# A change to a kernel

A Trainium2 kernel in Tile. Each change is traced through the code before it is run; then its result is given, and at the end why.

## The inputs

From the reference program:

~~~python
kernel_name = 'mk_seq_preln_d1_jaxref_r4_85541d'
_drawn_inputs = setup_inputs
def setup_inputs(seed: int=0):
    np.random.seed(seed)
    _w = jnp.asarray
    def _L0_attn_setup():
        import jax, jax.numpy as jnp
        import numpy as np
        B, T, D, H = (64, 128, 256, 256)
        key = jax.random.key(seed)
        k1, k2, k3 = jax.random.split(key, 3)
        scale = 0.02
        return {'x': jax.random.normal(k1, (B, T, D), dtype=jnp.float32), 'Wi': jax.random.normal(k2, (H, D), dtype=jnp.float32) * scale, 'bi': jnp.zeros((H,), dtype=jnp.float32), 'Wh': jax.random.normal(k3, (H, H), dtype=jnp.float32) * scale, 'bh': jnp.zeros((H,), dtype=jnp.float32)}
    _L0_attn_in = _L0_attn_setup()
    def _L0_ffn_setup():
        import jax, jax.numpy as jnp
        import numpy as np
        B, T, D = (4, 512, 256)
        H, DH, E, SEL = (8, 64, 5, 2)
        def _topk_mask(logits, k):
            _, idx = jax.lax.top_k(logits, k)
            return jnp.sum(jax.nn.one_hot(idx, logits.shape[-1], dtype=logits.dtype), axis=-2)
        key = jax.random.key(seed)
        ks = jax.random.split(key, 7)
        s = 0.02
        x = jax.random.normal(ks[0], (B, T, D), dtype=jnp.float32)
        Wq = jax.random.normal(ks[1], (D, H * DH), dtype=jnp.float32) * s
        Wk = jax.random.normal(ks[2], (D, H * DH), dtype=jnp.float32) * s
        Ws = jax.random.normal(ks[3], (D, H * E), dtype=jnp.float32) * s
        Wd = jax.random.normal(ks[4], (D, H * E), dtype=jnp.float32) * s
        Wv = jax.random.normal(ks[5], (E, D, DH), dtype=jnp.float32) * s
        Wo = jax.random.normal(ks[6], (E, DH, D), dtype=jnp.float32) * s
        return {'x': x, 'Wq': Wq, 'Wk': Wk, 'Ws': Ws, 'Wd': Wd, 'Wv': Wv, 'Wo': Wo}
    _L0_ffn_in = _L0_ffn_setup()
    _d = {'L0_attn_x': _L0_attn_in['x'], 'L0_attn_Wi': _L0_attn_in['Wi'], 'L0_attn_bi': _L0_attn_in['bi'], 'L0_attn_Wh': _L0_attn_in['Wh'], 'L0_attn_bh': _L0_attn_in['bh'], 'L0_ffn_Wq': _L0_ffn_in['Wq'], 'L0_ffn_Wk': _L0_ffn_in['Wk'], 'L0_ffn_Ws': _L0_ffn_in['Ws'], 'L0_ffn_Wd': _L0_ffn_in['Wd'], 'L0_ffn_Wv': _L0_ffn_in['Wv'], 'L0_ffn_Wo': _L0_ffn_in['Wo']}
    _x0 = _d['L0_attn_x']
    _d['L0_attn_x'] = jax.random.normal(jax.random.fold_in(jax.random.key(seed), 1), (2, 2048, 256), dtype=_x0.dtype)
    del _x0
    return _d
def setup_inputs(seed=0):
    import zlib
    import numpy as np
    out = dict(_drawn_inputs(seed))
    spreads = {'L0_attn_bi': (0.0, 0.1), 'L0_attn_bh': (0.0, 0.1)}
    factors = {'L0_ffn_Wq': 8.0,
     'L0_ffn_Wk': 8.0,
     'L0_ffn_Ws': 7.448,
     'L0_ffn_Wd': 5.795,
     'L0_ffn_Wv': 2.752,
     'L0_ffn_Wo': 2.773}
    for name, (base, spread) in spreads.items():
        noise = np.random.default_rng([zlib.crc32(name.encode()), seed]).standard_normal(out[name].shape)
        drawn = base * np.exp(spread * noise) if base else spread * noise
        out[name] = jnp.asarray(drawn.astype(out[name].dtype))
    for name, factor in factors.items():
        out[name] = (out[name] * factor).astype(out[name].dtype)
    return out
~~~

## The kernel

This version passes the check below. Parts that the changes do not touch are left out, as marked.

~~~python
from contextlib import ExitStack
import concourse.bass as bass
import concourse.tile as tile
from concourse import mybir
from concourse.masks import make_identity
from concourse._compat import with_exitstack
F32 = mybir.dt.float32
I32 = mybir.dt.int32
AF = mybir.ActivationFunctionType
ALU = mybir.AluOpType
AX = mybir.AxisListType
P = 128
EPS = 1e-5
PSUM = bass.MemoryType.PSUM
@with_exitstack
def pass_over(
    ctx: ExitStack,
    tc: tile.TileContext,
    x: bass.AP,
    WiT: bass.AP,
    bi: bass.AP,
    WhT: bass.AP,
# ... lines 23 to 27 left out
    Wv: bass.AP,
    Wo: bass.AP,
    out: bass.AP,
    again: bass.AP,
    slow: bool,
):
    nc = tc.nc
    tc_pool, mark = tc.tile_pool, "s" if slow else ""
    def tile_pool(name, **kw):
        return tc_pool(name=name + mark, **kw)
    B, T, D = x.shape
    E, _, DH = Wv.shape
    H = Wq.shape[1] // DH
    KC = D // P
    NCH = T // P
    NP = H // 2
    QB = 512
    NQ = T // QB
    QS = QB // P
    ED = E * DH
    HE = H * E
    SCALE = float(DH) ** -0.5
    const = ctx.enter_context(tile_pool(name="const", bufs=1))
    keep = ctx.enter_context(tile_pool(name="keep", bufs=1))
    early = ctx.enter_context(tile_pool(name="early", bufs=1))
    rw = ctx.enter_context(ExitStack())
    rconst = rw.enter_context(tile_pool(name="rconst", bufs=1))
    xt = []
    for c in range(NCH):
        t = rconst.tile([P, B, D], F32, tag=f"x{c}", name=f"x{c}")
        xt.append(t)
    dram = ctx.enter_context(tile_pool(name="dram", bufs=1, space=bass.MemoryType.DRAM))
    x1d = dram.tile([NCH, P, B, D], F32, name="x1d" + mark)
    yd = dram.tile([B, T // 512, P, 4, E, DH], F32, name="yd" + mark)
    xvd = dram.tile([B, NCH // 4, P, 4, DH, E], F32, name="xvd" + mark)
    def load_x(c):
        nc.sync.dma_start(
            out=xt[c], in_=x.rearrange("b (n s) d -> s n b d", s=NCH)[c]
        )
    load_x(0)
    wi = rconst.tile([P, KC, D], F32, name="wi")
    wh = rconst.tile([P, KC, D], F32, name="wh")
    bias = rconst.tile([P, 2, KC], F32, name="bias")
    bsum = rconst.tile([P, KC], F32, name="bsum")
# ... lines 72 to 76 left out
    ident = const.tile([P, P], F32, name="ident")
    make_identity(nc, ident)
    for c in range(1, NCH):
        load_x(c)
    wsd = const.tile([P, KC, 2 * HE], F32, name="wsd")
    nc.scalar.dma_start(out=wsd[:, :, 0:HE], in_=Ws.rearrange("(c p) g -> p c g", p=P))
    nc.scalar.dma_start(out=wsd[:, :, HE:], in_=Wd.rearrange("(c p) g -> p c g", p=P))
    wq = const.tile([P, KC, H * DH], F32, name="wq")
    wk = const.tile([P, KC, H * DH], F32, name="wk")
    wv = const.tile([P, KC, E, DH], F32, name="wv")
    wo = const.tile([P, (ED + P - 1) // P, D], F32, name="wo")
    nc.sync.dma_start(out=wq, in_=Wq.rearrange("(c p) h -> p c h", p=P))
    nc.sync.dma_start(out=wk, in_=Wk.rearrange("(c p) h -> p c h", p=P))
    for kc in range(KC):
        nc.sync.dma_start(
            out=wv[:, kc], in_=Wv[:, kc * P : (kc + 1) * P, :].rearrange("e p k -> p e k")
        )
    wo_rows = Wo.rearrange("e k d -> (e k) d")
    o_chunks = [(i, min(P, ED - i)) for i in range(0, ED, P)]
    nc.vector.memset(wo[:, len(o_chunks) - 1, :], 0.0)
    for i, (r0, n) in enumerate(o_chunks):
        nc.sync.dma_start(out=wo[0:n, i, :], in_=wo_rows[r0 : r0 + n, :])
    ones32 = const.tile([P, 32], F32, name="ones32")
    nc.vector.memset(ones32, 1.0)
    ramp = const.tile([P, E], F32, name="ramp")
    for e in range(E):
        nc.vector.memset(ramp[:, e : e + 1], float(e))
    xn2T = keep.tile([P, KC, B, T], F32, name="xn2T")
    gates_all = keep.tile([P, NCH, B, 2 * HE], F32, name="gates_all")
    ps_m = ctx.enter_context(tile_pool(name="ps_m", bufs=2, space=PSUM))
    def misc(shape, nm):
        return ps_m.tile(shape, F32, tag="m", name=nm)
    heads = [(b, h) for b in range(B) for h in range(H)]
    HC = NCH // 2
    k_of, q_of = {}, {}
    def keys(i, part):
        b, h = heads[i]
        if part == 0:
            k_of[i] = early.tile([P, HC, P], F32, tag="k", bufs=2, name=f"k{i}")
        pk = misc([P, HC // 2, P], f"pk{i}_{part}")
        c0 = part * HC
        xc = xn2T[:, :, b, :].rearrange("p k (c o n) -> p k c o n", o=2, n=P)
        for kc in range(KC):
            for o in range(2):
                for g in range(0, DH, 32):
                    at_col = o * DH + g
                    nc.tensor.matmul(
                        pk[at_col : at_col + 32],
                        lhsT=wk[:, kc, h * DH + g : h * DH + g + 32],
                        rhs=xc[:, kc, c0 // 2 : (c0 + HC) // 2, o, :],
                        start=kc == 0,
                        stop=kc == KC - 1,
                        tile_position=(0, at_col),
                    )
        nc.scalar.copy(k_of[i][:, c0 // 2 : (c0 + HC) // 2, :], pk)
    def queries(i, part):
        b, h = heads[i]
# ... lines 134 to 147 left out
        q = early.tile([P, QB], F32, tag="q", bufs=2, name=f"q{i}_{part}")
        qs = early.tile([P, QB], F32, tag="qs", bufs=2, name=f"qs{i}_{part}")
# ... lines 150 to 154 left out
    def stats(pool, mv, src, nm):
        st = pool.tile([P, 6], F32, tag="ln_st", name=f"st{nm}")
        nc.vector.bn_stats(st, src)
        nc.vector.bn_aggr(mv, st)
    def guess(pool, mv, n, nm):
        neg = pool.tile([P, n], F32, tag=f"ln_m{n}", name=f"m{nm}")
        nc.vector.tensor_scalar(neg, mv[:, :, 0], -1.0, None, ALU.mult)
        v = pool.tile([P, n], F32, tag=f"ln_v{n}", name=f"v{nm}")
        nc.vector.tensor_scalar(v, mv[:, :, 1], EPS, None, ALU.add)
        half = pool.tile([P, n], I32, tag=f"ln_i{n}", name=f"i{nm}")
        nc.vector.tensor_scalar(half, v.bitcast(I32), 1, None, ALU.logical_shift_right)
        y = pool.tile([P, n], I32, tag=f"ln_y{n}", name=f"y{nm}")
        nc.vector.tensor_scalar(y, half, -1.0, float(0x5F3759DF), ALU.mult, ALU.add)
        return neg, v, y.bitcast(F32)
    def newton(pool, v, y, n, steps, nm):
        for k in steps:
            a = pool.tile([P, n], F32, tag=f"ln_a{n}", name=f"a{nm}_{k}")
            nc.vector.scalar_tensor_tensor(a, y, -0.5, y, ALU.mult, ALU.mult)
            h = pool.tile([P, n], F32, tag=f"ln_h{n}", name=f"h{nm}_{k}")
            nc.vector.tensor_tensor(h, a, v, ALU.mult)
            z = pool.tile([P, n], F32, tag=f"ln_z{n}", name=f"z{nm}_{k}")
            nc.vector.scalar_tensor_tensor(z, h, 1.5, y, ALU.add, ALU.mult)
            y = z
        return y
    def scales(pool, mv, n, nm):
        neg, v, y = guess(pool, mv, n, nm)
        return neg, newton(pool, v, y, n, range(3), nm)
    def normalize(dst, src, neg, y, k, eng=nc.gpsimd):
        eng.tensor_scalar(
            dst, src, neg[:, k : k + 1], y[:, k : k + 1], ALU.add, ALU.mult
        )
    def choose(pool, b, c0, n, half, nm, logits):
# ... lines 187 to 190 left out
        rank = pool.tile([P, n, H, E], F32, tag="rank", bufs=1, name=f"rank{nm}")
# ... lines 192 to 195 left out
        if not half:
            sg = pool.tile([P, n, HE], F32, tag="sg", bufs=2, name=f"sg{nm}")
            nc.scalar.activation(sg, gl, AF.Tanh, scale=0.5)
        later = []
        for d in range(1, E):
            a = pool.tile([P, n, H, E - d], F32, tag=f"later{d}", bufs=1 + (1 < d < 4), name=f"lt{nm}_{d}")
            nc.vector.tensor_tensor(a, g0[:, :, :, d:E], g[:, :, :, 0 : E - d], ALU.is_gt)
            later.append(a)
        def count(d):
            lo, hi = rank[:, :, :, 0 : E - d], rank[:, :, :, d:E]
            nc.gpsimd.tensor_tensor(lo, lo, later[d - 1], ALU.add)
            nc.gpsimd.tensor_tensor(hi, hi, later[d - 1], ALU.subtract)
        def take():
            rank_ = rank.rearrange("p c h e -> p c (h e)")
            if half:
                nc.gpsimd.tensor_scalar(gl, rank_, 1.5, None, ALU.is_lt)
                return
            nc.gpsimd.tensor_scalar(sg, sg, 0.5, 0.5, ALU.mult, ALU.add)
            nc.gpsimd.tensor_scalar(rank_, rank_, 1.5, None, ALU.is_lt)
            nc.gpsimd.tensor_tensor(gl, rank_, sg, ALU.mult)
        return [lambda d=d: count(d) for d in range(1, E)] + [take]
    S = NCH
    NS = P
    NEWTON = 3
    rst = rw.enter_context(tile_pool(name="rst", bufs=1))
    xi = rst.tile([P, KC, S, B, NS], F32, name="xi")
    hs = rst.tile([P, KC, S, B, NS], F32, name="hs")
    ends = rst.tile([P, KC, B, NS + 1], F32, name="ends")
    ones = rst.tile([P, 1], F32, name="ones")
    nc.gpsimd.memset(ends, 0.0)
    nc.gpsimd.memset(ones, 1.0)
    with tile_pool(name="prep", bufs=3) as pp, tile_pool(
        name="lna", bufs=3
    ) as lnp, tile_pool(name="ps_xi", bufs=3, space=PSUM) as ps_xi, tile_pool(
        name="ps_t", bufs=3, space=PSUM
    ) as ps_t, tc.manual_schedule():
        norm_of, turned = {}, {}
        def measure(c0, n):
            mv = pp.tile([P, n * B, 2], F32, tag=f"mv{n}", name=f"mva{c0}")
            for c in range(c0, c0 + n):
                for b in range(B):
                    stats(lnp, mv[:, (c - c0) * B + b, :], xt[c][:, b, :], f"a{c}_{b}")
            neg, y = scales(lnp, mv, n * B, f"a{c0}")
            for c in range(c0, c0 + n):
                norm_of[c] = neg, y, (c - c0) * B
        def turn_in(c):
            neg, y, k = norm_of.pop(c)
            xn = pp.tile([P, B, D], F32, tag="xn", bufs=2, name=f"xn{c}")
            tp = ps_t.tile([P, KC, B, P], F32, tag="tp", name=f"tpa{c}")
            for b in range(B):
                normalize(xn[:, b, :], xt[c][:, b, :], neg, y, k + b)
                for kc in range(KC):
                    nc.tensor.transpose(tp[:, kc, b, :], xn[:, b, kc * P : (kc + 1) * P], ident)
            turned[c] = pp.tile([P, KC, B, P], F32, tag="xnT", bufs=2, name=f"xnT{c}")
            nc.scalar.copy(turned[c], tp)
        def project_in(c):
            xnT = turned.pop(c)
            for mc in range(KC):
                px = ps_xi.tile([P, B, P], F32, tag="px", name=f"px{c}_{mc}")
# ... lines 255 to 281 left out
    TOL = 4 * 2.0**-23
    GC = NCH // 2
    SKIP = 3
    sp = rw.enter_context(tile_pool(name="step", bufs=3))
    lnp = rw.enter_context(tile_pool(name="ln", bufs=2))
    ps_t = ctx.enter_context(ExitStack())
    pst = ps_t.enter_context(tile_pool(name="ps_tb", bufs=2, space=PSUM))
    mv2 = [sp.tile([P, GC, 2], F32, tag=f"mv{g}", bufs=1, name=f"mvb{g}") for g in range(2)]
    hv_of, root_of = {}, {}
    def step(nm, s, prev, h, ps_h):
        for b in range(B):
# ... lines 293 to 296 left out
            pre = sp.tile([P, KC, NS], F32, tag=f"pre{b}", name=f"pre{nm}_{s}_{b}")
            for mc in range(KC):
                ph = ps_h.tile([P, NS], F32, tag=f"ph{b}_{mc}", name=f"ph{nm}_{s}_{b}_{mc}")
# ... lines 300 to 309 left out
    def run(nm, from_zero, keep_states, ps_h, beside=None):
        prev = None if from_zero else (lambda kc, b: ends[:, kc, b, 0:NS])
        for s in range(SKIP if from_zero else 0, S):
# ... lines 313 to 316 left out
            else:
                h = sp.tile([P, KC, B, NS], F32, tag="h", name=f"h{nm}_{s}")
# ... lines 319 to 322 left out
    def turn_back(c, nm):
        tp = pst.tile([P, B, KC, P], F32, tag="tp", name=f"tpb{nm}{c}")
        for b in range(B):
            for kc in range(KC):
                nc.tensor.transpose(tp[:, b, kc, :], hs[:, kc, c, b, :], ident)
        hv_of[c] = sp.tile([P, B, D], F32, tag="hv", bufs=2, name=f"hv{nm}{c}")
        nc.scalar.copy(hv_of[c], tp.rearrange("p b c d -> p b (c d)"))
    def add_back(c, eng):
        eng.tensor_tensor(xt[c], xt[c], hv_of.pop(c), ALU.add)
        nc.sync.dma_start(out=x1d[c], in_=xt[c])
    def stats_back(c, nm):
        stats(lnp, mv2[c // GC][:, c % GC, :], xt[c][:, 0, :], f"b{nm}{c}")
    def roots(mv, n, nm, pool=lnp, split=False):
        ps = misc([P, 4, n], f"rt{nm}")
        m, v, z = ps[:, 0], ps[:, 1], (ps[:, 2], ps[:, 3])
        r = pool.tile([P, 6, n], F32, tag=f"root{n}", bufs=2 if pool is lnp else 1, name=f"root{nm}")
        half, a, i = r[:, 3], r[:, 4], r[:, 5].bitcast(I32)
# ... lines 340 to 365 left out
    def norm_back(c, nm, eng):
        neg, y, off = root_of[c // GC]
        xn = sp.tile([P, 2, D], F32, tag="xn2", bufs=GC // 2, name=f"xn2{nm}_{c}")
        for o in range(2):
            x1, k = xt[c + o][:, 0, :], c % GC + o
            if eng[o] is nc.scalar:
                nc.scalar.activation(
                    xn[:, o, :], x1, AF.Identity, bias=off[:, k : k + 1], scale=y[:, k : k + 1]
                )
            else:
                normalize(xn[:, o, :], x1, neg, y, k, eng[o])
        return xn
    def turn_norm(c, xn, nm):
        tp = pst.tile([P, KC, 2, P], F32, tag="tp", name=f"tpc{nm}{c}")
        for o in range(2):
            for kc in range(KC):
                nc.tensor.transpose(tp[:, kc, o, :], xn[:, o, kc * P : (kc + 1) * P], ident)
        nc.scalar.copy(
            xn2T[:, :, 0, c * P : (c + 2) * P], tp.rearrange("p k o n -> p k (o n)")
        )
# ... lines 386 to 406 left out
    def logits(c0):
        pg = pst.tile([P, B * D], F32, tag="tp", name=f"pgd{c0}")[:, : 4 * 2 * HE]
# ... lines 409 to 419 left out
    def compare():
        N = KC * B * NS
        off = sp.tile([P, KC, B, NS], F32, tag="off", bufs=1, name="off")
        nc.vector.tensor_tensor(off, hs[:, :, S - 1], ends[:, :, :, 1:], ALU.subtract)
        good = sp.tile([P, KC, B, NS], F32, tag="good", bufs=1, name="good")
        nc.vector.tensor_scalar(good, off, TOL, None, ALU.is_le)
        nc.vector.scalar_tensor_tensor(good, off, -TOL, good, ALU.is_ge, ALU.mult)
        count = sp.tile([P, 1], F32, tag="count", bufs=1, name="count")
        nc.vector.tensor_reduce(count, good.rearrange("p c b n -> p (c b n)"), AX.X, ALU.add)
        pc = misc([1, 1], "pc")
        nc.tensor.matmul(pc, lhsT=count, rhs=ones, start=True, stop=True)
        nc.vector.tensor_scalar(again, pc, float(P * N) - 0.5, None, ALU.is_lt)
    with tile_pool(name="ps_h", bufs=1, space=PSUM) as ps_h:
# ... lines 433 to 452 left out
    with tc.manual_schedule():
# ... lines 454 to 460 left out
        keys(0, 0)
        if not slow:
            compare()
        logits(4)
        for c in range(GC, S, 2):
            turn_norm(c, xn_of.pop(c), "d")
    ps_t.close()
    rw.close()
    U_T = NCH // 4
    LAG = U_T + 2
    RING = (LAG + 4, LAG + 3)
    big = ctx.enter_context(tile_pool(name="big", bufs=1))
    ap = ctx.enter_context(tile_pool(name="attn", bufs=2))
    four = ctx.enter_context(tile_pool(name="four", bufs=1))
    ps_o = ctx.enter_context(tile_pool(name="ps_o", bufs=1, space=PSUM))
    scores_only = ctx.enter_context(ExitStack())
    ps_s = scores_only.enter_context(tile_pool(name="ps_s", bufs=2, space=PSUM))
    units = [(i, n) for i in range(len(heads)) for n in range(NQ)]
    NT = len(units) * U_T
    v_of, xq_of, y_of = {}, {}, {}
    ring, m_of, mm_of, mx_of, top_of, o_of, den_of = {}, {}, {}, {}, {}, {}, {}
    def by_quarters(dst, b, c, w):
        for kc in range(KC):
            for g in range(0, P, 32):
                nc.tensor.matmul(
                    dst[g : g + 32],
                    lhsT=xn2T[:, kc, b, c * P + g : c * P + g + 32],
                    rhs=w[:, kc],
                    start=kc == 0,
                    stop=kc == KC - 1,
                    tile_position=(0, g),
                )
    def experts(b, c):
        pv = misc([P, E, DH], f"pv{b}_{c}")
        by_quarters(pv.rearrange("p e k -> p (e k)"), b, c, wv.rearrange("p c e k -> p c (e k)"))
        xw = ap.tile([P, DH, E], F32, tag="xw", bufs=2, name=f"xw{b}_{c}")
        nc.scalar.copy(xw, pv.rearrange("p e k -> p k e"))
        nc.sync.dma_start(out=xvd[b, c // 4, :, c % 4], in_=xw)
    def first_experts(c):
        part = c // 4
        if c % 4 == 0:
            tag = ("y", "y", "xq", "pro")[part]
            xq_of[0, part] = four.tile([P, 4, DH, E], F32, tag=tag, bufs=1 + (tag == "y"), name=f"xf{part}")
        xq = xq_of[0, part]
        pv = ps_o.tile([P, E, DH], F32, tag="d", name=f"pvf{c}") if c % 2 else misc([P, E, DH], f"pvf{c}")
        by_quarters(pv.rearrange("p e k -> p (e k)"), 0, c, wv.rearrange("p c e k -> p c (e k)"))
        nc.scalar.copy(xq[:, c % 4], pv.rearrange("p e k -> p k e"))
        if c % 4 == 3:
            nc.sync.dma_start(out=xvd[0, part], in_=xq)
    def fetch(i, part):
        xq = four.tile([P, 4, DH, E], F32, tag="xq", bufs=1, name=f"xq{i}_{part}")
        nc.sync.dma_start(out=xq, in_=xvd[heads[i][0], part])
        xq_of[i, part] = xq
    def mix(i, part):
        b, h = heads[i]
        if part == 0:
            v_of[i] = ap.tile([P, NCH, DH], F32, tag="v", name=f"v{i}")
        w = gates_all[:, 4 * part : 4 * part + 4, b, h * E : (h + 1) * E]
        wp = misc([P, 4, E], f"wp{i}_{part}")
        nc.vector.tensor_copy(wp, w)
        xq = xq_of[i, part]
        nc.vector.tensor_tensor(
            xq, xq, wp.unsqueeze(2).to_broadcast([P, 4, DH, E]), ALU.mult
        )
    def mix_sum(i, part):
        xq = xq_of.pop((i, part))
        nc.vector.tensor_reduce(v_of[i][:, 4 * part : 4 * part + 4, :], xq, AX.X, ALU.add)
    def scores(t):
        i, n = units[t // HC]
        c = t % HC
        ss = ps_s.tile([P, 2, QB], F32, tag="s", name=f"s{t}")
# ... lines 532 to 543 left out
    def stage(t, ss):
        p = ap.tile([P, 2, QB], F32, tag=f"p{t % 2}", bufs=RING[t % 2], name=f"p{t}")
        nc.scalar.copy(p, ss)
        ring[t] = p
    def largest(t, ss):
        u, c = t // HC, t % HC
        if c == 1:
            m_of[u] = ap.tile([P, 2, QB], F32, tag="mx", bufs=1, name=f"m{u}")
# ... lines 552 to 555 left out
        half = misc([P, QB], f"mh{u}")
        nc.vector.tensor_tensor(half, ss[:, 0, :], m[:, 0, :], ALU.max)
        nc.vector.tensor_tensor(m[:, 1, :], ss[:, 1, :], m[:, 1, :], ALU.max)
        mm_of[u] = ap.tile([P, QB], F32, tag="mm", bufs=1, name=f"mm{u}")
        nc.vector.tensor_tensor(mm_of[u], half, m[:, 1, :], ALU.max)
        m_of.pop(u)
    spare = {}
    def other(nm):
        return spare["pool"].tile([P, QB], F32, tag="z", name=nm)
    def turn_max(u):
        pm = misc([P, QS, P], f"pm{u}")
        mm = mm_of.pop(u)
        for s in range(QS):
            nc.tensor.transpose(pm[:, s, :], mm[:, s * P : (s + 1) * P], ident)
        mx_of[u] = (pm, ap.tile([P, QS], F32, tag="mq", name=f"mq{u}"))
    def reduce_max(u):
        pm, mq = mx_of[u]
        nc.vector.tensor_reduce(mq, pm, AX.X, ALU.max)
    def spread_max(u):
        _, mq = mx_of[u]
        if spare:
            pt = other(f"pt{u}_").rearrange("p (s q) -> p s q", q=P)
        else:
            pt = misc([P, QS, P], f"pt{u}")
        for s in range(QS):
            nc.tensor.transpose(pt[:, s, :], mq[:, s : s + 1].to_broadcast([P, P]), ident)
        pt = pt.rearrange("p s q -> p (s q)")
        if u in top_of:
            top_of[u] = (pt, top_of[u][1])
            return
        top_of[u] = (pt, ap.tile([P, QB], F32, tag="top", name=f"top{u}"))
        nc.scalar.copy(top_of[u][1], pt)
    def subtract(t, on_vector=False):
        u, c = t // HC, t % HC
        p = ring[t]
        on_vector |= c < 2
        eng, top = (nc.vector, top_of[u][0]) if on_vector else (nc.gpsimd, top_of[u][1])
        eng.tensor_tensor(p, p, top.unsqueeze(1).to_broadcast([P, 2, QB]), ALU.subtract)
    def exponential(t):
        nc.scalar.activation(ring[t], ring[t], AF.Exp)
    def products(t):
        u, c = t // HC, t % HC
        i, _ = units[u]
        if c == 0:
            o_of[u] = ps_o.tile([P, QB], F32, tag="o", name=f"o{u}")
        for o in range(2):
            for g in range(0, DH, 32):
                at_col = o * DH + g
                nc.tensor.matmul(
                    o_of[u][at_col : at_col + 32, :],
                    lhsT=v_of[i][:, 2 * c + o, g : g + 32],
                    rhs=ring[t][:, o, :],
                    start=c == 0,
                    stop=c == HC - 1,
                    tile_position=(0, at_col),
                )
    def fold(t):
        nc.gpsimd.dma_start(out=ring[t], in_=ring.pop(t + 1), accum_op=ALU.add)
    def sums(t, t1, first, last):
        u = t // HC
        if first:
            den_of[u] = ps_o.tile([P, QB], F32, tag="d", name=f"d{u}")
        for g in range(4):
            nc.tensor.matmul(
                den_of[u][32 * g : 32 * (g + 1), :],
                lhsT=ones32,
                rhs=ring[(t, t1)[g // 2]][:, g % 2, :],
                start=first,
                stop=last,
                tile_position=(0, 32 * g),
            )
        ring.pop(t)
        ring.pop(t1)
    def take(u):
        o = o_of.pop(u)
        os = ap.tile([P, QB], F32, tag="os", bufs=1, name=f"os{u}")
        nc.scalar.copy(os[0:DH, :], o[0:DH, :])
        nc.vector.tensor_tensor(os[0:DH, :], o[DH:P, :], os[0:DH, :], ALU.add)
        o_of["s", u] = os
    def take_sums(u):
        d, os = den_of.pop(u), o_of["s", u]
        nc.scalar.copy(os[DH:P, :], d[DH:P, :])
        nc.vector.tensor_tensor(os[DH:P, :], d[0:DH, :], os[DH:P, :], ALU.add)
    def weigh(u):
        i, n = units[u]
        b, h = heads[i]
        os = o_of.pop(("s", u))
        po = misc([P, QS, P], f"po{u}")
        for s in range(QS):
            nc.tensor.transpose(po[:, s, :], os[:, s * P : (s + 1) * P], ident)
        den = ap.tile([P, QS], F32, tag="den", name=f"den{u}")
        nc.vector.tensor_reduce(
            den, po.rearrange("p s (g r) -> p s g r", r=32)[:, :, 2:4, 0], AX.X, ALU.add
        )
        rec = po[:, :, DH + 1 : DH + 2]
        nc.vector.reciprocal(rec, den.unsqueeze(2))
        mask = gates_all[:, n * QS : (n + 1) * QS, b, HE + h * E : HE + (h + 1) * E]
        mr = ap.tile([P, QS, E], F32, tag="mr", name=f"mr{u}")
        nc.vector.tensor_tensor(mr, rec.to_broadcast([P, QS, E]), mask, ALU.mult)
        return po, mr
    def masked(dst, po, mr, s, n):
        nc.vector.tensor_tensor(
            dst,
            po[:, s : s + n, 0:DH].unsqueeze(2).to_broadcast([P, n, E, DH]),
            mr[:, s : s + n].unsqueeze(3).to_broadcast([P, n, E, DH]),
            ALU.mult,
        )
    def close(u):
        i, n = units[u]
        b, h = heads[i]
        po, mr = weigh(u)
        pr = four.tile([P, QS, E, DH], F32, tag="pro", bufs=1, name=f"pro{u}")
        masked(pr, po, mr, 0, QS)
        o_of["p", u] = pr
    def fetch_y(u):
        i, n = units[u]
        b, _ = heads[i]
        y_of[b, n] = four.tile([P, QS, E, DH], F32, tag="y", bufs=2, name=f"y{b}_{n}")
        nc.sync.dma_start(out=y_of[b, n], in_=yd[b, n])
    def close_last(u, outs):
        i, n = units[u]
        b, _ = heads[i]
        po, mr = weigh(u)
        y = y_of[b, n]
        pr = four.tile([P, QS, E, DH], F32, tag="pro", bufs=1, name=f"pro{u}")
        def ready(s):
            masked(pr[:, s : s + 1], po, mr, s, 1)
            nc.vector.tensor_tensor(y[:, s], y[:, s], pr[:, s], ALU.add)
        ready(0)
        project_out(*outs[0])
        ready(1)
        project_out(*outs[1], True)
        for s in range(QS):
            turn_out(*outs[2 + s])
            if s + 2 < QS:
                ready(s + 2)
            if s:
                project_out(*outs[1 + s], s % 2 == 0)
        project_out(*outs[-1], True)
    def gather(u):
        i, n = units[u]
        b, h = heads[i]
        pr = o_of.pop(("p", u))
        if h == 0:
            nc.sync.dma_start(out=yd[b, n], in_=pr)
        elif h < H - 1:
            nc.gpsimd.dma_start(out=yd[b, n], in_=pr, accum_op=ALU.add)
        else:
            y = y_of[b, n]
            nc.gpsimd.tensor_tensor(y, y, pr, ALU.add)
    yT_of = {"n": 0}
    yT_all = [big.tile([P, len(o_chunks), P], F32, name=f"yT{k}") for k in range(2)]
    for yT in yT_all:
        nc.gpsimd.memset(yT[:, len(o_chunks) - 1, :], 0.0)
    def turn_out(b, c):
        yf = y_of[b, c // QS][:, c % QS].rearrange("p e k -> p (e k)")
        py = other(f"py{b}_{c}")[:, : len(o_chunks) * P] if spare else misc([P, len(o_chunks) * P], f"py{b}_{c}")
        py = py.rearrange("p (k n) -> p k n", n=P)
        for k, (r0, m) in enumerate(o_chunks):
            nc.tensor.transpose(py[0:m, k, :], yf[:, r0 : r0 + m], ident)
        yT = yT_all[yT_of["n"] % 2]
        yT_of["n"] += 1
        full = sum(m == P for _, m in o_chunks)
        nc.scalar.copy(yT[:, 0:full, :], py[:, 0:full, :])
        for k, (r0, m) in enumerate(o_chunks):
            if m < P:
                nc.scalar.copy(yT[0:m, k, :], py[0:m, k, :])
        z = yT_of.pop(("z", b, c), None)
        if z is None:
            z = ap.tile([P, D], F32, tag="z", bufs=3, name=f"z{b}_{c}")
            nc.sync.dma_start(out=z, in_=x1d[c, :, b, :])
        yT_of[b, c] = (yT, z)
    def load_z(b, n):
        z = ap.tile([P, QS, D], F32, tag="p1", bufs=RING[1], name=f"zz{b}_{n}")
        nc.sync.dma_start(out=z, in_=x1d[n * QS : (n + 1) * QS, :, b, :].rearrange("c p d -> p c d"))
        for s in range(QS):
            yT_of["z", b, n * QS + s] = z[:, s, :]
    def project_out(b, c, at_end=False):
        yT, z = yT_of.pop((b, c))
        pz = other(f"pz{b}_{c}")[:, :D] if at_end else misc([P, D], f"pz{b}_{c}")
        for k, (r0, m) in enumerate(o_chunks):
            for g in range(0, P, 32):
                nc.tensor.matmul(
                    pz[g : g + 32],
                    lhsT=yT[:, k, g : g + 32],
                    rhs=wo[:, k, :],
                    start=k == 0,
                    stop=k == len(o_chunks) - 1,
                    tile_position=(0, g),
                )
        nc.vector.tensor_tensor(z, pz, z, ALU.add)
        nc.sync.dma_start(out=out[b].rearrange("(n s) d -> s n d", s=NCH)[c], in_=z)
    late = {}
    def load_late(b, c):
        late["x", c] = ap.tile([P, D], F32, tag="xl", name=f"xl{b}_{c}_{len(late)}")
        nc.sync.dma_start(out=late["x", c], in_=x1d[c, :, b, :])
    def stats_late(b, c):
        if c == 0:
            late["mv"] = ap.tile([P, NCH, 2], F32, tag="mvl", bufs=1, name=f"mvl{b}")
        stats(ap, late["mv"][:, c, :], late["x", c], f"l{b}_{c}")
    def scales_late(b, part):
        if part == 0:
            late["r"] = roots(late["mv"], NCH, f"l{b}", ap, True)
            next(late["r"])
            next(late["r"])
        else:
            *_, late["s"] = late["r"]
    def normalize_late(b, c):
        normalize(late["x", c], late["x", c], *late["s"][:2], c)
    def turn_late(b, c):
        tp = misc([P, KC, P], f"tpl{b}_{c}")
        for kc in range(KC):
            nc.tensor.transpose(tp[:, kc, :], late["x", c][:, kc * P : (kc + 1) * P], ident)
        nc.scalar.copy(xn2T[:, :, b, c * P : (c + 1) * P], tp)
    def logits_late(b, c):
        pg = misc([P, 2 * HE], f"pgl{b}_{c}")
        by_quarters(pg, b, c, wsd)
        nc.scalar.copy(gates_all[:, c, b, :], pg)
    def logits_first(c0):
        pg = misc([P, 4, 2 * HE], f"pgf{c0}")
        for c in range(c0, c0 + 4):
            for kc in range(KC):
                nc.tensor.matmul(
                    pg[:, c - c0, :],
                    lhsT=xn2T[:, kc, 0, c * P : (c + 1) * P],
                    rhs=wsd[:, kc, :],
                    start=kc == 0,
                    stop=kc == KC - 1,
                )
        nc.scalar.copy(gates_all[:, c0 : c0 + 4, 0, :], pg)
    def gates(b, part, half, at_once):
        logits = misc([P, HC, HE], f"lg{b}_{part}_{half}")
        todo = choose(ap, b, part * HC, HC, half, f"{b}_{part}_{half}", logits)
        for f in todo if at_once else ():
            f()
        late["c"] = [] if at_once else todo
    def gates_go_on():
        late["c"].pop(0)()
    before, between, first_behind, behind = {}, {}, {}, {}
    def at(table, T, f, *a):
        table.setdefault(T, []).append(lambda: f(*a))
    H_T = NQ * U_T
# ... lines 798 to 804 left out
    for i, (b, h) in enumerate(heads):
# ... lines 806 to 815 left out
        for part in range(4):
            if i == 0:
                at(behind, (3, 5, 6, 7)[part], mix, i, part)
                at(behind, (3, 5, 6, 7)[part], mix_sum, i, part)
            else:
                T = T0 + U_T * (part - 2) + 2
                at(behind, T - 2, fetch, i, part)
                at(behind, T, mix, i, part)
                at(before, T + 1, mix_sum, i, part)
        if h == H - 3 and b + 1 < B:
            for c in range(NCH):
                T = T0 + c // 2 * U_T + 1
                at(before if c % 2 else behind, T + c % 2, experts, b + 1, c)
    for b in range(1, B):
        T0 = (b - 1) * H * H_T + 2 * LAG + 3
        for c in range(NCH):
            T = T0 + c // 2 * U_T
            at(behind, T - 2 + c % 2, load_late, b, c)
            at(between, T + c % 2, stats_late, b, c)
        T0 += NCH // 2 * U_T
        for part in range(2):
            at(behind, T0 + 3, scales_late, b, part)
            T0 += U_T
        for c in range(NCH):
            T = T0 + c // 2 * U_T + c % 2
            at(behind, T - 2, load_late, b, c)
            at(behind, T, normalize_late, b, c)
            at(behind, T + 2, turn_late, b, c)
            at(behind if c % 2 else before, T + 3, logits_late, b, c)
        T0 += 2 * NCH + U_T
        for part in range(2):
            for half in range(2):
                at(behind, T0, gates, b, part, half, False)
                for k in range(E):
                    at(behind, T0 + 1 + k, gates_go_on)
                T0 += 2 * U_T
        assert T0 <= b * H * H_T
    for u, (i, n) in enumerate(units):
        b, h = heads[i]
        T1 = (u + 1) * U_T
        if T1 < NT:
            at(first_behind, T1, spread_max, u)
        outs = [(b, n * QS + s) for s in range(QS)]
        if T1 + LAG < NT and h == H - 1:
            at(behind, T1 + LAG, fetch_y, u)
        if T1 + LAG + 1 < NT - 1:
            at(behind, T1 + LAG + 1, take_sums, u)
            at(behind, T1 + LAG + 2, close, u)
            at(behind, T1 + LAG + 3 + (h < H - 1), gather, u)
        if h == H - 1 and n < NQ - 3:
            T = T1 + LAG + 4
            for o, t, p in zip(outs, (0, 1, 3, 3), (1, 2, 3, 4)):
                if T + t < NT:
                    at(before if o[1] % QS == 2 else behind, T + t, turn_out, *o)
                if T + p < NT:
                    at(behind if o[1] % QS == 2 else before, T + p, project_out, *o)
        if h == H - 1 and b < B - 1 and n >= NQ - 3:
            T = T1 + LAG + 4
            for o, t, p in zip(outs, (0, 1, 3, 3), (1, 2, 3, 4)):
                at(before if o[1] % QS == 2 else behind, T + t, turn_out, *o)
                at(behind if o[1] % QS == 2 else before, T + p, project_out, *o)
    def drain():
        w, v, u = len(units) - 3, len(units) - 2, len(units) - 1
        tv, tu = HC * v, HC * u
        outs = [(B - 1, c) for c in range(NCH)]
        turned, projected = 2, 1
        def turn(n=1):
            nonlocal turned
            for _ in range(n):
                turn_out(*outs[turned])
                turned += 1
        def project(n=1):
            nonlocal projected
            for _ in range(n):
                project_out(*outs[projected])
                projected += 1
        load_z(B - 1, NQ - 3)
        load_z(B - 1, NQ - 2)
        spread_max(v)
        turn_max(u)
        subtract(tv + 6, True)
        subtract(tv + 7)
        reduce_max(u)
        take_sums(w)
        exponential(tv + 5)
        project()
# ... lines 902 to 907 left out
        exponential(tv + 7)
        subtract(tu, True)
        close(w)
        gather(w)
        turn()
        exponential(tu)
        subtract(tu + 1, True)
        exponential(tu + 1)
        subtract(tu + 7)
        subtract(tu + 2, True)
        products(tv + 6)
        products(tv + 7)
        fold(tv + 6)
        turn()
        fetch_y(v)
        project()
        load_z(B - 1, NQ - 1)
        take(v)
        sums(tv, tv + 2, True, False)
        exponential(tu + 2)
        subtract(tu + 3, True)
        exponential(tu + 3)
        subtract(tu + 4, True)
        project()
        products(tu)
        products(tu + 1)
        turn()
        fold(tu)
        subtract(tu + 5, True)
        exponential(tu + 4)
        turn()
        project()
        products(tu + 2)
        products(tu + 3)
        fold(tu + 2)
        sums(tv + 4, tv + 6, False, True)
        take_sums(v)
        exponential(tu + 5)
        subtract(tu + 6, True)
        turn()
        project()
        exponential(tu + 6)
# ... lines 950 to 952 left out
        turn()
        fetch_y(u)
        project()
# ... lines 956 to 960 left out
        project()
        sums(tu, tu + 2, True, False)
        sums(tu + 4, tu + 5, False, False)
        sums(tu + 6, tu + 7, False, True)
        take_sums(u)
        turn()
        turn()
        project()
        turn()
        project()
        turn()
        close_last(u, outs[-QS - 2 :])
    with tc.manual_schedule():
        for T in range(NT):
            new = (2 * T, 2 * T + 1)
            sub = [t for t in (2 * (T - LAG + 1), 2 * (T - LAG + 1) + 1) if 0 <= t < 2 * NT]
            old = [t for t in (2 * (T - LAG), 2 * (T - LAG) + 1) if 0 <= t < 2 * NT]
            u_old = (T - LAG) // U_T - 1
            done = (T - LAG) % U_T == 0 and 0 <= u_old < len(units)
            fresh = sub and sub[0] % HC == 0
            if done:
                take(u_old)
# ... lines 983 to 986 left out
            if T % U_T == 0:
                stage(new[1], ss[1])
                if T > 0:
                    turn_max(T // U_T - 1)
                    reduce_max(T // U_T - 1)
                for f in between.pop(T, []):
                    f()
                largest(new[1], ss[1])
            else:
                for f in between.pop(T, []):
                    f()
                largest(new[1], ss[1])
# ... lines 999 to 1003 left out
            if fresh:
                subtract(sub[1])
            k = T - LAG
            first = T % U_T == 0
            if first and k > 0:
# ... lines 1009 to 1028 left out
        spare["pool"] = ctx.enter_context(tile_pool(name="ps_z", bufs=4, space=PSUM))
        drain()
@with_exitstack
def rnn_then_switchhead_kernel(ctx: ExitStack, tc: tile.TileContext, *args):
    nc = tc.nc
    flags = ctx.enter_context(tc.tile_pool(name="flags", bufs=1))
    again = flags.tile([1, 1], I32, name="again")
    pass_over(tc, *args, again, False)
    flag = nc.values_load(again[0:1, 0:1], min_val=0, max_val=1)
    with tc.If(flag > 0):
        pass_over(tc, *args, again, True)
# ... lines 1040 to 1051 left out
):
# ... lines 1053 to 1070 left out
    for name, a in ins.items():
        a = np.ascontiguousarray(a)
        arrays[f"in_{name}"] = a
        args.append(
            nc.dram_tensor(f"in_{name}", a.shape, mybir.dt.from_np(a.dtype), kind="ExternalInput").ap()
        )
    o = nc.dram_tensor("out_0", tuple(L0_attn_x.shape), F32, kind="ExternalOutput").ap()
# ... lines 1078 to 1082 left out
~~~

## The check

Each version is built for the chip and then run in the instruction-level simulator with its race detector on. The run must end, and the outputs must be finite and agree with the reference within bounds. A version can fail by a data race, a semaphore race, a deadlock, NaN or inf, wrong values, a read of memory that it has not written, or a refusal by the build. The simulator fills memory that was never written with NaN and refuses most reads of bytes that still belong to an earlier tile. Tile gives a tile its slot at its first write; tiles of one tag take their slots in the order in which the code first writes them, while other ready work may be reordered; a deadlock over slots is found when the kernel is built.

## Change 1, to the kernel above

~~~diff
--- before.py
+++ after.py
@@ -58,7 +58,7 @@
         xt.append(t)
     dram = ctx.enter_context(tile_pool(name="dram", bufs=1, space=bass.MemoryType.DRAM))
     x1d = dram.tile([NCH, P, B, D], F32, name="x1d" + mark)
-    yd = dram.tile([B, T // 512, P, 4, E, DH], F32, name="yd" + mark)
+    yd = dram.tile([B, T // 512, P, E, 4, DH], F32, name="yd" + mark)
     xvd = dram.tile([B, NCH // 4, P, 4, DH, E], F32, name="xvd" + mark)
     def load_x(c):
         nc.sync.dma_start(
@@ -84,18 +84,15 @@
     wq = const.tile([P, KC, H * DH], F32, name="wq")
     wk = const.tile([P, KC, H * DH], F32, name="wk")
     wv = const.tile([P, KC, E, DH], F32, name="wv")
-    wo = const.tile([P, (ED + P - 1) // P, D], F32, name="wo")
+    wo = const.tile([P, E, D], F32, name="wo")
     nc.sync.dma_start(out=wq, in_=Wq.rearrange("(c p) h -> p c h", p=P))
     nc.sync.dma_start(out=wk, in_=Wk.rearrange("(c p) h -> p c h", p=P))
     for kc in range(KC):
         nc.sync.dma_start(
             out=wv[:, kc], in_=Wv[:, kc * P : (kc + 1) * P, :].rearrange("e p k -> p e k")
         )
-    wo_rows = Wo.rearrange("e k d -> (e k) d")
-    o_chunks = [(i, min(P, ED - i)) for i in range(0, ED, P)]
-    nc.vector.memset(wo[:, len(o_chunks) - 1, :], 0.0)
-    for i, (r0, n) in enumerate(o_chunks):
-        nc.sync.dma_start(out=wo[0:n, i, :], in_=wo_rows[r0 : r0 + n, :])
+    for p0 in range(0, P, DH):
+        nc.sync.dma_start(out=wo[p0 : p0 + DH], in_=Wo.rearrange("e k d -> k e d"))
     ones32 = const.tile([P, 32], F32, name="ones32")
     nc.vector.memset(ones32, 1.0)
     ramp = const.tile([P, E], F32, name="ramp")
@@ -493,7 +490,7 @@
     def experts(b, c):
         pv = misc([P, E, DH], f"pv{b}_{c}")
         by_quarters(pv.rearrange("p e k -> p (e k)"), b, c, wv.rearrange("p c e k -> p c (e k)"))
-        xw = ap.tile([P, DH, E], F32, tag="xw", bufs=2, name=f"xw{b}_{c}")
+        xw = ap.tile([P, DH, E], F32, tag="w", bufs=4, name=f"xw{b}_{c}")
         nc.scalar.copy(xw, pv.rearrange("p e k -> p k e"))
         nc.sync.dma_start(out=xvd[b, c // 4, :, c % 4], in_=xw)
     def first_experts(c):
@@ -656,42 +653,38 @@
     def masked(dst, po, mr, s, n):
         nc.vector.tensor_tensor(
             dst,
-            po[:, s : s + n, 0:DH].unsqueeze(2).to_broadcast([P, n, E, DH]),
-            mr[:, s : s + n].unsqueeze(3).to_broadcast([P, n, E, DH]),
+            po[:, s : s + n, 0:DH].unsqueeze(1).to_broadcast([P, E, n, DH]),
+            mr[:, s : s + n].rearrange("p s e -> p e s").unsqueeze(3).to_broadcast([P, E, n, DH]),
             ALU.mult,
         )
     def close(u):
         i, n = units[u]
         b, h = heads[i]
         po, mr = weigh(u)
-        pr = four.tile([P, QS, E, DH], F32, tag="pro", bufs=1, name=f"pro{u}")
+        pr = four.tile([P, E, QS, DH], F32, tag="pro", bufs=1, name=f"pro{u}")
         masked(pr, po, mr, 0, QS)
         o_of["p", u] = pr
     def fetch_y(u):
         i, n = units[u]
         b, _ = heads[i]
-        y_of[b, n] = four.tile([P, QS, E, DH], F32, tag="y", bufs=2, name=f"y{b}_{n}")
+        y_of[b, n] = four.tile([P, E, QS, DH], F32, tag="y", bufs=2, name=f"y{b}_{n}")
         nc.sync.dma_start(out=y_of[b, n], in_=yd[b, n])
     def close_last(u, outs):
         i, n = units[u]
         b, _ = heads[i]
         po, mr = weigh(u)
         y = y_of[b, n]
-        pr = four.tile([P, QS, E, DH], F32, tag="pro", bufs=1, name=f"pro{u}")
+        pr = four.tile([P, E, QS, DH], F32, tag="pro", bufs=1, name=f"pro{u}")
         def ready(s):
-            masked(pr[:, s : s + 1], po, mr, s, 1)
-            nc.vector.tensor_tensor(y[:, s], y[:, s], pr[:, s], ALU.add)
+            masked(pr[:, :, s : s + 2], po, mr, s, 2)
+            nc.vector.tensor_tensor(y[:, :, s : s + 2], y[:, :, s : s + 2], pr[:, :, s : s + 2], ALU.add)
         ready(0)
-        project_out(*outs[0])
-        ready(1)
+        project_out(*outs[0], True)
+        turn_out(*outs[1])
+        ready(2)
         project_out(*outs[1], True)
-        for s in range(QS):
-            turn_out(*outs[2 + s])
-            if s + 2 < QS:
-                ready(s + 2)
-            if s:
-                project_out(*outs[1 + s], s % 2 == 0)
-        project_out(*outs[-1], True)
+        turn_out(*outs[2])
+        project_out(*outs[2], True)
     def gather(u):
         i, n = units[u]
         b, h = heads[i]
@@ -704,50 +697,62 @@
             y = y_of[b, n]
             nc.gpsimd.tensor_tensor(y, y, pr, ALU.add)
     yT_of = {"n": 0}
-    yT_all = [big.tile([P, len(o_chunks), P], F32, name=f"yT{k}") for k in range(2)]
-    for yT in yT_all:
-        nc.gpsimd.memset(yT[:, len(o_chunks) - 1, :], 0.0)
+    yT_one = big.tile([P, E, P], F32, name="yT")
     def turn_out(b, c):
-        yf = y_of[b, c // QS][:, c % QS].rearrange("p e k -> p (e k)")
-        py = other(f"py{b}_{c}")[:, : len(o_chunks) * P] if spare else misc([P, len(o_chunks) * P], f"py{b}_{c}")
-        py = py.rearrange("p (k n) -> p k n", n=P)
-        for k, (r0, m) in enumerate(o_chunks):
-            nc.tensor.transpose(py[0:m, k, :], yf[:, r0 : r0 + m], ident)
-        yT = yT_all[yT_of["n"] % 2]
+        y = y_of[b, c // QS]
         yT_of["n"] += 1
-        full = sum(m == P for _, m in o_chunks)
-        nc.scalar.copy(yT[:, 0:full, :], py[:, 0:full, :])
-        for k, (r0, m) in enumerate(o_chunks):
-            if m < P:
-                nc.scalar.copy(yT[0:m, k, :], py[0:m, k, :])
-        z = yT_of.pop(("z", b, c), None)
-        if z is None:
-            z = ap.tile([P, D], F32, tag="z", bufs=3, name=f"z{b}_{c}")
-            nc.sync.dma_start(out=z, in_=x1d[c, :, b, :])
-        yT_of[b, c] = (yT, z)
+        yT = yT_one
+        if spare:
+            yT = ap.tile([P, 2, QB], F32, tag="p0", bufs=RING[0], name=f"yT{b}_{c}")
+            yT = yT.rearrange("p o q -> p (o q)")[:, : E * P].rearrange("p (e n) -> p e n", n=P)
+        for e0, e1 in ((0, E // 2 + 1), (E // 2 + 1, E)):
+            nm = f"py{b}_{c}_{e0}"
+            py = (other(nm) if spare else misc([P, QB], nm))[:, : (e1 - e0) * P]
+            py = py.rearrange("p (e n) -> p e n", n=P)
+            for e in range(e0, e1):
+                nc.tensor.transpose(
+                    py[:, e - e0, :],
+                    y[:, e, c % QS : c % QS + 2, :].rearrange("p s k -> p (s k)"),
+                    ident,
+                )
+            nc.scalar.copy(yT[:, e0:e1, :], py)
+        for o in range(2):
+            if ("z", b, c + o) not in yT_of:
+                load_z1(b, c + o)
+        yT_of[b, c] = yT
+    def load_z1(b, c):
+        yT_of["z", b, c] = ap.tile([P, D], F32, tag="w", bufs=4, name=f"z{b}_{c}")
+        nc.sync.dma_start(out=yT_of["z", b, c], in_=x1d[c, :, b, :])
     def load_z(b, n):
         z = ap.tile([P, QS, D], F32, tag="p1", bufs=RING[1], name=f"zz{b}_{n}")
         nc.sync.dma_start(out=z, in_=x1d[n * QS : (n + 1) * QS, :, b, :].rearrange("c p d -> p c d"))
         for s in range(QS):
             yT_of["z", b, n * QS + s] = z[:, s, :]
     def project_out(b, c, at_end=False):
-        yT, z = yT_of.pop((b, c))
-        pz = other(f"pz{b}_{c}")[:, :D] if at_end else misc([P, D], f"pz{b}_{c}")
-        for k, (r0, m) in enumerate(o_chunks):
-            for g in range(0, P, 32):
-                nc.tensor.matmul(
-                    pz[g : g + 32],
-                    lhsT=yT[:, k, g : g + 32],
-                    rhs=wo[:, k, :],
-                    start=k == 0,
-                    stop=k == len(o_chunks) - 1,
-                    tile_position=(0, g),
-                )
-        nc.vector.tensor_tensor(z, pz, z, ALU.add)
-        nc.sync.dma_start(out=out[b].rearrange("(n s) d -> s n d", s=NCH)[c], in_=z)
+        yT = yT_of.pop((b, c))
+        pzs = []
+        for o in range(2):
+            nm = f"pz{b}_{c + o}"
+            pzs.append(other(nm)[:, :D] if at_end else misc([P, D], nm))
+        for e in range(E):
+            for o, pz in enumerate(pzs):
+                half = slice(o * DH, (o + 1) * DH)
+                for g in range(0, P, 32):
+                    nc.tensor.matmul(
+                        pz[g : g + 32],
+                        lhsT=yT[half, e, g : g + 32],
+                        rhs=wo[half, e, :],
+                        start=e == 0,
+                        stop=e == E - 1,
+                        tile_position=(o * DH, g),
+                    )
+        for o, pz in enumerate(pzs):
+            z = yT_of.pop(("z", b, c + o))
+            nc.vector.tensor_tensor(z, pz, z, ALU.add)
+            nc.sync.dma_start(out=out[b].rearrange("(n s) d -> s n d", s=NCH)[c + o], in_=z)
     late = {}
     def load_late(b, c):
-        late["x", c] = ap.tile([P, D], F32, tag="xl", name=f"xl{b}_{c}_{len(late)}")
+        late["x", c] = ap.tile([P, D], F32, tag="w", bufs=4, name=f"xl{b}_{c}_{len(late)}")
         nc.sync.dma_start(out=late["x", c], in_=x1d[c, :, b, :])
     def stats_late(b, c):
         if c == 0:
@@ -850,47 +855,40 @@
                     at(behind, T0 + 1 + k, gates_go_on)
                 T0 += 2 * U_T
         assert T0 <= b * H * H_T
+    PLACES = [(0, (behind, 0), (before, 1)), (2, (behind, 1), (behind, 3))]
     for u, (i, n) in enumerate(units):
         b, h = heads[i]
         T1 = (u + 1) * U_T
         if T1 < NT:
             at(first_behind, T1, spread_max, u)
-        outs = [(b, n * QS + s) for s in range(QS)]
         if T1 + LAG < NT and h == H - 1:
             at(behind, T1 + LAG, fetch_y, u)
         if T1 + LAG + 1 < NT - 1:
             at(behind, T1 + LAG + 1, take_sums, u)
             at(behind, T1 + LAG + 2, close, u)
             at(behind, T1 + LAG + 3 + (h < H - 1), gather, u)
-        if h == H - 1 and n < NQ - 3:
+        if h == H - 1 and (n < NQ - 3 or b < B - 1):
             T = T1 + LAG + 4
-            for o, t, p in zip(outs, (0, 1, 3, 3), (1, 2, 3, 4)):
-                if T + t < NT:
-                    at(before if o[1] % QS == 2 else behind, T + t, turn_out, *o)
-                if T + p < NT:
-                    at(behind if o[1] % QS == 2 else before, T + p, project_out, *o)
-        if h == H - 1 and b < B - 1 and n >= NQ - 3:
-            T = T1 + LAG + 4
-            for o, t, p in zip(outs, (0, 1, 3, 3), (1, 2, 3, 4)):
-                at(before if o[1] % QS == 2 else behind, T + t, turn_out, *o)
-                at(behind if o[1] % QS == 2 else before, T + p, project_out, *o)
+            for o, (tab, t), (tab1, t1) in PLACES:
+                if T + max(t, t1) < NT:
+                    at(tab, T + t, turn_out, b, n * QS + o)
+                    at(tab1, T + t1, project_out, b, n * QS + o)
     def drain():
         w, v, u = len(units) - 3, len(units) - 2, len(units) - 1
         tv, tu = HC * v, HC * u
-        outs = [(B - 1, c) for c in range(NCH)]
-        turned, projected = 2, 1
-        def turn(n=1):
+        outs = [(B - 1, c) for c in range(0, NCH, 2)]
+        turned, projected = 1, 1
+        def turn():
             nonlocal turned
-            for _ in range(n):
-                turn_out(*outs[turned])
-                turned += 1
-        def project(n=1):
+            turn_out(*outs[turned])
+            turned += 1
+        def project():
             nonlocal projected
-            for _ in range(n):
-                project_out(*outs[projected])
-                projected += 1
+            project_out(*outs[projected])
+            projected += 1
+        for c in range(2, QS):
+            load_z1(B - 1, c)
         load_z(B - 1, NQ - 3)
-        load_z(B - 1, NQ - 2)
         spread_max(v)
         turn_max(u)
         subtract(tv + 6, True)
@@ -898,7 +896,7 @@
         reduce_max(u)
         take_sums(w)
         exponential(tv + 5)
-        project()
+        turn()
         spread_max(u)
         products(tv + 4)
         products(tv + 5)
@@ -909,7 +907,7 @@
         subtract(tu, True)
         close(w)
         gather(w)
-        turn()
+        project()
         exponential(tu)
         subtract(tu + 1, True)
         exponential(tu + 1)
@@ -918,24 +916,20 @@
         products(tv + 6)
         products(tv + 7)
         fold(tv + 6)
-        turn()
         fetch_y(v)
-        project()
-        load_z(B - 1, NQ - 1)
+        load_z(B - 1, NQ - 2)
         take(v)
         sums(tv, tv + 2, True, False)
         exponential(tu + 2)
         subtract(tu + 3, True)
         exponential(tu + 3)
         subtract(tu + 4, True)
-        project()
+        turn()
         products(tu)
         products(tu + 1)
-        turn()
         fold(tu)
         subtract(tu + 5, True)
         exponential(tu + 4)
-        turn()
         project()
         products(tu + 2)
         products(tu + 3)
@@ -945,20 +939,18 @@
         exponential(tu + 5)
         subtract(tu + 6, True)
         turn()
-        project()
         exponential(tu + 6)
         products(tu + 4)
         products(tu + 5)
         exponential(tu + 7)
-        turn()
         fetch_y(u)
+        load_z(B - 1, NQ - 1)
         project()
         close(v)
         gather(v)
         products(tu + 6)
         products(tu + 7)
         take(u)
-        project()
         sums(tu, tu + 2, True, False)
         sums(tu + 4, tu + 5, False, False)
         sums(tu + 6, tu + 7, False, True)
@@ -966,10 +958,7 @@
         turn()
         turn()
         project()
-        turn()
-        project()
-        turn()
-        close_last(u, outs[-QS - 2 :])
+        close_last(u, outs[-3:])
     with tc.manual_schedule():
         for T in range(NT):
             new = (2 * T, 2 * T + 1)
~~~

### Trace

1. Hunks, in order.
- `yd` becomes `[B, T//512, P, E, 4, DH]`. `wo` becomes `[P, E, D]` and is loaded twice, once per 64-partition half. The memset and `o_chunks` go.
- `experts`: `xw` moves to tag `w`, bufs 4.
- `masked`, `close`, `fetch_y`, `close_last`: `pr` and `y` become `[P, E, QS, DH]`, and `ready` handles two chunks.
- `turn_out`/`project_out` work on a pair of chunks: one `yT` (or a `p0` slot once `spare` is set), two `pz` tiles, row tiles at 0 and 64. `z` and `xl` move to tag `w`.
- `PLACES` schedules pairs, and `drain` is re-counted for pairs.

2. Numbers: P=128, B=2, T=2048, D=256, H=8, DH=64, E=5, NCH=16, NQ=4, QS=4, HC=8, U_T=4, LAG=6, RING=(10, 9), 64 units, NT=256.

3. Values. `y[:, e, c%QS : c%QS+2, :]` has strides 64 and 1, so `(s k)` merges into 128 contiguous columns. Its transpose puts chunk c+o, feature k, on partition o·64+k. `wo[p0:p0+DH]` holds `Wo[e, k]` on p0+k. The matmul contracts `yT[half, e, g:g+32]` (64×32) with `wo[half, e, :]` (64×256) over e=0..4, which is the 320-long sum. `masked` writes `[E, n, DH]`, with `po` broadcast over E and `mr` permuted to `p e s`: the same products in another layout. `yd[b, n]` matches `pr` and `y` in shape. Values agree.

4. Unwritten bytes? The removed memsets covered padding of a third chunk. Now every transpose fills 128 rows. The copies write `yT[:, 0:3]` from 384 columns and `yT[:, 3:5]` from 256, each inside one 512-column bank. The two DMAs fill all 128 partitions of `wo`. Nothing unwritten is read.

5. Row tiles and PSUM. The Trainium skill says matmuls of different row tiles must not access one bank at the same time. Here o=0 writes `pzs[0]` and o=1 writes `pzs[1]`, two live tiles and so two banks. Within a bank, `start` at e=0 is given once per 32-partition quadrant, and its clear reaches only that bank's written quadrants, so the interleaved groups do not disturb each other. Start partitions 0/64 match `tile_position=(o * DH, g)`, and output starts match g.

6. Can two `pz` tiles starve on `misc`, which has two slots? Before `spare`, `spread_max` keeps `pt` in one slot from `first_behind` at T≡0 (mod 4) until the vector subtracts of c<2 at T≡1. For a closing unit T=T1+10≡2, so projects fall at T+1≡3 in `before` and T+3≡1 in `behind`. At 3 no `pt` is held. At 1, `subtract(sub[1])` under `if fresh` is printed before `k = T - LAG`, but the lines that run `behind` and subtract `sub[0]` are left out. If `behind` runs after them, as its name implies, the vector queue already holds the releasing subtracts. The other holder, `roots` in the two `scales_late` parts, comes at T=50 and at T=54, while projects start at T=127.

7. `turn_out` at T+2≡0 may find `pt` in one slot. Its two `py` tiles then take the other in turn, each released by the scalar copy issued right after its transposes.

8. `yT_one`: turn T, project T+1, turn T+2, project T+3, next unit's turn T+4. Writes and reads alternate, and Tile orders the copy after the matmuls that read the old contents.

9. Pair counts. For b=1, n=0: u=60, T1=244, T=254. The first place ends at 255<256, so pair 0 is turned and projected in the loop. The second would need 257 and is skipped. `drain` starts with both counters at 1, consistent. In the old code 10 turns and 9 projects were needed and exactly that many are printed, so the left-out drain lines hold none. New turns: outs 1, 2, 3, then 4 and 5. Projects: 1, 2, 3, 4. `close_last` gets outs 5, 6, 7, projects 5, turns 6 after `ready(0)`, and turns 7 after `ready(2)`. All eight pairs come out.

10. `y` slots (2). `fetch_y(v)` needs y of n=0, whose last reader is the turn of outs[1], earlier. `fetch_y(u)` needs n=1, last read by the turn of outs[3], also earlier. `gather(w)` precedes turn 2, and `gather(v)` precedes turn 4.

11. `z` keys. Chunks 2 and 3 come from `load_z1`, 4–7 from the first `load_z`, 8–11 and 12–15 from the later ones, each before its pop. Pair 0 loads its own.

12. `p0` at drain: tv, tv+2, tv+4, tv+6 and tu..tu+6 make 8 live of 10, leaving two for `yT`. Turn 1's is freed by project 1, and `sums(tv, tv+2)` frees two more before turn 2. `p1`: tv+3, tv+5, tv+7, tu+1, +3, +5, +7 make 7, plus one `zz` at first: 8 of 9; `fold(tv + 6)` frees one before the second `zz`, and `fold(tu)` and `fold(tu + 2)` two more before the third.

13. `ps_z` (4 banks): `pt` of u is held until `subtract(tu + 6, True)`. Turns 1 and 2 use two tiles each from the remaining three. Turn 3 follows that subtract. In `close_last`, `po` holds a `misc` slot, and every project there uses `other`.

14. Tag `w`, 4 slots: `xl` had two slots before; `xw` is short-lived; `z` needs two per pair, at T≥126, after the late loads. A free slot always comes from work already issued.

15. Space. The attention phase changes by −7680+5120 (`w`), −3072+2560 (`yT`) and +2048 (`wo`): −1024. The recurrence phase gains 2048. Const 17184 + keep 43008 + early 16384 + rconst 36928 + rst 67648 + step 28832 + ln about 448 + flags 32 = 210464, against about 208 KiB. That leaves about 2,400 bytes for tiles in left-out lines. The total cannot be formed exactly, but the printed lines fit.

16. New operands. `ready` uses three free dims, and `masked` takes one PSUM input (`po`) and one SBUF input (`mr`). Both halves of each matmul's operands start on the same partition. All legal.

17. Weighing: no printed line breaks. The riskiest new access is the pair of `pz` tiles filling both `misc` slots at T≡1, closed by `subtract(sub[1])` standing ahead of the deferred work. Remaining doubts are the 2.4 KB margin and the unseen order of `behind`. A pass is expected.

Verdict before the run: it passes the check (chance of passing: 82 in 100).

### Result

The version passed the check.

## Why change 1 passed

A near version deadlocked:

~~~text
DeadlockException: Deadlock detected!
Tile pz1_11_17064 (needed by I-17069, InstMatmult from kernel.py::741) is waiting for a slot of tag 'm' of pool 'ps_m' (bufs=2); all of that tag's slots are held by po63_17050, pz1_10_17063.
If the tiles on a line above must be live at the same time, raise bufs= for their tag or give some of them another tag.
  line 1067, in kernel: with tile.TileContext(nc) as tc:
~~~

From that version to this one:

~~~diff
--- before.py
+++ after.py
@@ -680,5 +680,5 @@
             nc.vector.tensor_tensor(y[:, :, s : s + 2], y[:, :, s : s + 2], pr[:, :, s : s + 2], ALU.add)
         ready(0)
-        project_out(*outs[0])
+        project_out(*outs[0], True)
         turn_out(*outs[1])
         ready(2)
~~~

The place that broke in the near version is the first projection in `close_last`. `weigh(u)` takes `po` from `misc`, pool `ps_m`, tag `m`, two slots. `ready(2)`, written after that projection, still reads `po`, so its slot stays held.

The new `project_out` needs two `pz` tiles together. Its `for e in range(E)` loop alternates between them, and neither is released until its add into `z` after the loop. With `po` that makes three live tiles for two slots.

The near version called `project_out(*outs[0])`, so both tiles came from `misc`. Its message names exactly this: `pz1_11_17064` waits while `po63_17050` and `pz1_10_17063` hold the slots. `outs[0]` there is chunk 10, the pair 10 and 11. `ready(2)` stands behind the waiting matmul, so `po` could not be freed.

This version passes `True`. Both tiles then come from `other`, tag `z` of `ps_z`, four slots, and the adds release them. The kernel before the change made the same call without `True`, but its `project_out` took one `pz`: with `po`, two tiles in two slots.

The rule, from the message and the code: tiles of one tag live together must not outnumber its `bufs`.

On a chip. No chip run of this version is shown, and a pass in the simulator leaves that open.

The trace in hindsight. The forecast was right. Step 13 decided it: `po` holds a `misc` slot and every project in `close_last` uses `other`.

Step 7, "`turn_out` at T+2≡0", is false: `PLACES` has `(behind, 1)`, so T+1≡3. Step 8, "turn T+2", is false likewise; alternation survives if `before` runs ahead of `behind`, as the names imply (the lines that run them are left out): at T+1 the first project is in `before` and the second turn in `behind`. Step 13, "Turns 1 and 2 use two tiles each from the remaining three", is false for turn 1, which precedes `spread_max(u)`.

Step 17 ranked the T≡1 place as riskiest instead of `close_last`. Step 6 rested on left-out lines for where `behind` runs. The pass settles that doubt and the margin of about 2,400 bytes.

To carry over. When a helper is changed to hold two tiles of a tag at once, recount that tag's slots at every call, adding any tile of the tag that a later line still reads.
